# First-chunk start-up: loads split between the SP and ACT queues, with first-chunk gather placement and ReLU order revised

A Trainium2 kernel in raw Bass, reviewed for correctness before it was run.

## The reference

~~~python
import numpy as np
import jax
import jax.numpy as jnp
def _softmax(x, axis=-1):
    return jax.nn.softmax(x, axis=axis)
def _gelu(x):
    return jax.nn.gelu(x, approximate=True)
def _silu(x):
    return jax.nn.silu(x)
def _sigmoid(x):
    return jax.nn.sigmoid(x)
def _layernorm(x, axis=-1, eps=1e-05):
    m = jnp.mean(x, axis=axis, keepdims=True)
    v = jnp.var(x, axis=axis, keepdims=True)
    return (x - m) / jnp.sqrt(v + eps)
def _scatter_add(tgt, idx, src, axis=0):
    return tgt.at[idx].add(src)
def _segment_sum(src, seg, n):
    return jax.ops.segment_sum(src, seg, n)
kernel_name = 'mk_dlrm_tower_d1_rec_r8_291c66'
def setup_inputs(seed: int=0):
    np.random.seed(seed)
    _w = jnp.asarray
    def _rec_inputs():
        import jax
        import jax.numpy as jnp
        _tk = jax.random.key(seed)
        dense_ctx = jax.random.normal(jax.random.fold_in(_tk, 190), (512, 16), jnp.float32)
        ids = jnp.stack([jax.random.randint(jax.random.fold_in(_tk, 200 + f), (512,), 0, v, jnp.int32) for f, v in enumerate([12500, 12500, 1000, 1250, 12500, 125000, 1000, 1250, 1250, 1000, 1250, 1000, 12500, 12500, 12500, 1250, 1000, 12500, 1000, 125000, 12500, 1250, 12500, 125000, 125000, 1250, 1000, 1250, 1000, 1250, 125000, 1250, 12500, 125000, 1000, 1250, 125000, 12500, 12500])], axis=1)
        tbl_0 = 0.05 * jax.random.normal(jax.random.fold_in(_tk, 500 + 0), (12500, 16), jnp.float32)
        tbl_1 = 0.05 * jax.random.normal(jax.random.fold_in(_tk, 500 + 1), (12500, 16), jnp.float32)
        tbl_2 = 0.05 * jax.random.normal(jax.random.fold_in(_tk, 500 + 2), (1000, 16), jnp.float32)
        tbl_3 = 0.05 * jax.random.normal(jax.random.fold_in(_tk, 500 + 3), (1250, 16), jnp.float32)
        tbl_4 = 0.05 * jax.random.normal(jax.random.fold_in(_tk, 500 + 4), (12500, 16), jnp.float32)
        tbl_5 = 0.05 * jax.random.normal(jax.random.fold_in(_tk, 500 + 5), (125000, 16), jnp.float32)
        tbl_6 = 0.05 * jax.random.normal(jax.random.fold_in(_tk, 500 + 6), (1000, 16), jnp.float32)
        tbl_7 = 0.05 * jax.random.normal(jax.random.fold_in(_tk, 500 + 7), (1250, 16), jnp.float32)
        tbl_8 = 0.05 * jax.random.normal(jax.random.fold_in(_tk, 500 + 8), (1250, 16), jnp.float32)
        tbl_9 = 0.05 * jax.random.normal(jax.random.fold_in(_tk, 500 + 9), (1000, 16), jnp.float32)
        tbl_10 = 0.05 * jax.random.normal(jax.random.fold_in(_tk, 500 + 10), (1250, 16), jnp.float32)
        tbl_11 = 0.05 * jax.random.normal(jax.random.fold_in(_tk, 500 + 11), (1000, 16), jnp.float32)
        tbl_12 = 0.05 * jax.random.normal(jax.random.fold_in(_tk, 500 + 12), (12500, 16), jnp.float32)
        tbl_13 = 0.05 * jax.random.normal(jax.random.fold_in(_tk, 500 + 13), (12500, 16), jnp.float32)
        tbl_14 = 0.05 * jax.random.normal(jax.random.fold_in(_tk, 500 + 14), (12500, 16), jnp.float32)
        tbl_15 = 0.05 * jax.random.normal(jax.random.fold_in(_tk, 500 + 15), (1250, 16), jnp.float32)
        tbl_16 = 0.05 * jax.random.normal(jax.random.fold_in(_tk, 500 + 16), (1000, 16), jnp.float32)
        tbl_17 = 0.05 * jax.random.normal(jax.random.fold_in(_tk, 500 + 17), (12500, 16), jnp.float32)
        tbl_18 = 0.05 * jax.random.normal(jax.random.fold_in(_tk, 500 + 18), (1000, 16), jnp.float32)
        tbl_19 = 0.05 * jax.random.normal(jax.random.fold_in(_tk, 500 + 19), (125000, 16), jnp.float32)
        tbl_20 = 0.05 * jax.random.normal(jax.random.fold_in(_tk, 500 + 20), (12500, 16), jnp.float32)
        tbl_21 = 0.05 * jax.random.normal(jax.random.fold_in(_tk, 500 + 21), (1250, 16), jnp.float32)
        tbl_22 = 0.05 * jax.random.normal(jax.random.fold_in(_tk, 500 + 22), (12500, 16), jnp.float32)
        tbl_23 = 0.05 * jax.random.normal(jax.random.fold_in(_tk, 500 + 23), (125000, 16), jnp.float32)
        tbl_24 = 0.05 * jax.random.normal(jax.random.fold_in(_tk, 500 + 24), (125000, 16), jnp.float32)
        tbl_25 = 0.05 * jax.random.normal(jax.random.fold_in(_tk, 500 + 25), (1250, 16), jnp.float32)
        tbl_26 = 0.05 * jax.random.normal(jax.random.fold_in(_tk, 500 + 26), (1000, 16), jnp.float32)
        tbl_27 = 0.05 * jax.random.normal(jax.random.fold_in(_tk, 500 + 27), (1250, 16), jnp.float32)
        tbl_28 = 0.05 * jax.random.normal(jax.random.fold_in(_tk, 500 + 28), (1000, 16), jnp.float32)
        tbl_29 = 0.05 * jax.random.normal(jax.random.fold_in(_tk, 500 + 29), (1250, 16), jnp.float32)
        tbl_30 = 0.05 * jax.random.normal(jax.random.fold_in(_tk, 500 + 30), (125000, 16), jnp.float32)
        tbl_31 = 0.05 * jax.random.normal(jax.random.fold_in(_tk, 500 + 31), (1250, 16), jnp.float32)
        tbl_32 = 0.05 * jax.random.normal(jax.random.fold_in(_tk, 500 + 32), (12500, 16), jnp.float32)
        tbl_33 = 0.05 * jax.random.normal(jax.random.fold_in(_tk, 500 + 33), (125000, 16), jnp.float32)
        tbl_34 = 0.05 * jax.random.normal(jax.random.fold_in(_tk, 500 + 34), (1000, 16), jnp.float32)
        tbl_35 = 0.05 * jax.random.normal(jax.random.fold_in(_tk, 500 + 35), (1250, 16), jnp.float32)
        tbl_36 = 0.05 * jax.random.normal(jax.random.fold_in(_tk, 500 + 36), (125000, 16), jnp.float32)
        tbl_37 = 0.05 * jax.random.normal(jax.random.fold_in(_tk, 500 + 37), (12500, 16), jnp.float32)
        tbl_38 = 0.05 * jax.random.normal(jax.random.fold_in(_tk, 500 + 38), (12500, 16), jnp.float32)
        _rk = jax.random.fold_in(_tk, 7)
        W_top1 = 0.0606339 * jax.random.normal(jax.random.fold_in(_tk, 801), (272, 512), jnp.float32)
        W_top2 = 0.0441942 * jax.random.normal(jax.random.fold_in(_tk, 802), (512, 256), jnp.float32)
        W_top3 = 0.0625 * jax.random.normal(jax.random.fold_in(_tk, 803), (256, 1), jnp.float32)
        b_top1 = jnp.zeros((512,), jnp.float32)
        b_top2 = jnp.zeros((256,), jnp.float32)
        return (dense_ctx, ids, tbl_0, tbl_1, tbl_2, tbl_3, tbl_4, tbl_5, tbl_6, tbl_7, tbl_8, tbl_9, tbl_10, tbl_11, tbl_12, tbl_13, tbl_14, tbl_15, tbl_16, tbl_17, tbl_18, tbl_19, tbl_20, tbl_21, tbl_22, tbl_23, tbl_24, tbl_25, tbl_26, tbl_27, tbl_28, tbl_29, tbl_30, tbl_31, tbl_32, tbl_33, tbl_34, tbl_35, tbl_36, tbl_37, tbl_38, W_top1, b_top1, W_top2, b_top2, W_top3)
    dense_ctx, ids, tbl_0, tbl_1, tbl_2, tbl_3, tbl_4, tbl_5, tbl_6, tbl_7, tbl_8, tbl_9, tbl_10, tbl_11, tbl_12, tbl_13, tbl_14, tbl_15, tbl_16, tbl_17, tbl_18, tbl_19, tbl_20, tbl_21, tbl_22, tbl_23, tbl_24, tbl_25, tbl_26, tbl_27, tbl_28, tbl_29, tbl_30, tbl_31, tbl_32, tbl_33, tbl_34, tbl_35, tbl_36, tbl_37, tbl_38, W_top1, b_top1, W_top2, b_top2, W_top3 = _rec_inputs()
    def _L0_rec_setup():
        import jax, jax.numpy as jnp
        import numpy as np
        B, F0, D = (256, 39, 16)
        LAYER_SIZES = [128, 128, 128]
        key = jax.random.key(seed)
        ks = jax.random.split(key, 1 + 2 * len(LAYER_SIZES))
        inputs = jax.random.normal(ks[0], (B, F0, D), dtype=jnp.float32)
        out = {'inputs': inputs}
        field_nums = [F0]
        for i, size in enumerate(LAYER_SIZES):
            fk = field_nums[-1]
            fan_in = F0 * fk
            scale = np.sqrt(2.0 / (fan_in + size)).astype(np.float32)
            out[f'w{i}'] = jax.random.normal(ks[1 + 2 * i], (F0, fk, size), dtype=jnp.float32) * scale
            out[f'b{i}'] = jnp.zeros((size,), dtype=jnp.float32)
            field_nums.append(size // 2)
        return out
    _L0_rec_all = _L0_rec_setup()
    _L0_rec_in = {k: v for k, v in _L0_rec_all.items() if k in ('w0', 'w1', 'w2', 'b0', 'b1', 'b2')}
    del _L0_rec_all
    return {'dense_ctx': dense_ctx, 'ids': ids, 'tbl_0': tbl_0, 'tbl_1': tbl_1, 'tbl_2': tbl_2, 'tbl_3': tbl_3, 'tbl_4': tbl_4, 'tbl_5': tbl_5, 'tbl_6': tbl_6, 'tbl_7': tbl_7, 'tbl_8': tbl_8, 'tbl_9': tbl_9, 'tbl_10': tbl_10, 'tbl_11': tbl_11, 'tbl_12': tbl_12, 'tbl_13': tbl_13, 'tbl_14': tbl_14, 'tbl_15': tbl_15, 'tbl_16': tbl_16, 'tbl_17': tbl_17, 'tbl_18': tbl_18, 'tbl_19': tbl_19, 'tbl_20': tbl_20, 'tbl_21': tbl_21, 'tbl_22': tbl_22, 'tbl_23': tbl_23, 'tbl_24': tbl_24, 'tbl_25': tbl_25, 'tbl_26': tbl_26, 'tbl_27': tbl_27, 'tbl_28': tbl_28, 'tbl_29': tbl_29, 'tbl_30': tbl_30, 'tbl_31': tbl_31, 'tbl_32': tbl_32, 'tbl_33': tbl_33, 'tbl_34': tbl_34, 'tbl_35': tbl_35, 'tbl_36': tbl_36, 'tbl_37': tbl_37, 'tbl_38': tbl_38, 'W_top1': W_top1, 'b_top1': b_top1, 'W_top2': W_top2, 'b_top2': b_top2, 'W_top3': W_top3, 'L0_rec_w0': _L0_rec_in['w0'], 'L0_rec_w1': _L0_rec_in['w1'], 'L0_rec_w2': _L0_rec_in['w2'], 'L0_rec_b0': _L0_rec_in['b0'], 'L0_rec_b1': _L0_rec_in['b1'], 'L0_rec_b2': _L0_rec_in['b2']}
def reference(dense_ctx, ids, tbl_0, tbl_1, tbl_2, tbl_3, tbl_4, tbl_5, tbl_6, tbl_7, tbl_8, tbl_9, tbl_10, tbl_11, tbl_12, tbl_13, tbl_14, tbl_15, tbl_16, tbl_17, tbl_18, tbl_19, tbl_20, tbl_21, tbl_22, tbl_23, tbl_24, tbl_25, tbl_26, tbl_27, tbl_28, tbl_29, tbl_30, tbl_31, tbl_32, tbl_33, tbl_34, tbl_35, tbl_36, tbl_37, tbl_38, W_top1, b_top1, W_top2, b_top2, W_top3, L0_rec_w0, L0_rec_w1, L0_rec_w2, L0_rec_b0, L0_rec_b1, L0_rec_b2):
    import jax
    import jax.numpy as jnp
    def _L0_rec_ref(inputs, w0, w1, w2, b0, b1, b2):
        import jax, jax.numpy as jnp
        import numpy as np
        B, F0, D = (256, 39, 16)
        LAYER_SIZES = [128, 128, 128]
        x0 = inputs
        xk = inputs
        params = [(w0, b0), (w1, b1), (w2, b2)]
        n_layers = len(params)
        direct = []
        for idx, (W, b) in enumerate(params):
            z = jnp.einsum('bhd,bkd,hks->bsd', x0, xk, W) + b[None, :, None]
            z = jax.nn.relu(z)
            if idx != n_layers - 1:
                half = z.shape[1] // 2
                xk = z[:, :half, :]
                direct.append(z[:, half:, :])
            else:
                direct.append(z)
        logit = jnp.sum(jnp.concatenate(direct, axis=1), axis=-1)
        return logit
    e = jnp.stack([tbl_0[ids[:, 0]], tbl_1[ids[:, 1]], tbl_2[ids[:, 2]], tbl_3[ids[:, 3]], tbl_4[ids[:, 4]], tbl_5[ids[:, 5]], tbl_6[ids[:, 6]], tbl_7[ids[:, 7]], tbl_8[ids[:, 8]], tbl_9[ids[:, 9]], tbl_10[ids[:, 10]], tbl_11[ids[:, 11]], tbl_12[ids[:, 12]], tbl_13[ids[:, 13]], tbl_14[ids[:, 14]], tbl_15[ids[:, 15]], tbl_16[ids[:, 16]], tbl_17[ids[:, 17]], tbl_18[ids[:, 18]], tbl_19[ids[:, 19]], tbl_20[ids[:, 20]], tbl_21[ids[:, 21]], tbl_22[ids[:, 22]], tbl_23[ids[:, 23]], tbl_24[ids[:, 24]], tbl_25[ids[:, 25]], tbl_26[ids[:, 26]], tbl_27[ids[:, 27]], tbl_28[ids[:, 28]], tbl_29[ids[:, 29]], tbl_30[ids[:, 30]], tbl_31[ids[:, 31]], tbl_32[ids[:, 32]], tbl_33[ids[:, 33]], tbl_34[ids[:, 34]], tbl_35[ids[:, 35]], tbl_36[ids[:, 36]], tbl_37[ids[:, 37]], tbl_38[ids[:, 38]]], axis=1)
    z = _L0_rec_ref(e, L0_rec_w0, L0_rec_w1, L0_rec_w2, L0_rec_b0, L0_rec_b1, L0_rec_b2)
    z = z.reshape(z.shape[0], -1)
    h = jnp.concatenate([z, dense_ctx], axis=1)
    h = jnp.maximum(h @ W_top1 + b_top1, 0.0)
    h = jnp.maximum(h @ W_top2 + b_top2, 0.0)
    y = h @ W_top3
    return y
_drawn_inputs = setup_inputs
def setup_inputs(seed=0):
    import zlib
    import numpy as np
    out = dict(_drawn_inputs(seed))
    spreads = {'b_top1': (0.0, 2.0),
     'b_top2': (0.0, 2.0),
     'L0_rec_b0': (0.0, 0.354),
     'L0_rec_b1': (0.0, 0.519),
     'L0_rec_b2': (0.0, 0.8)}
    factors = {'tbl_0': 8.0,
     'tbl_1': 8.0,
     'tbl_2': 8.0,
     'tbl_3': 8.0,
     'tbl_4': 8.0,
     'tbl_5': 8.0,
     'tbl_6': 8.0,
     'tbl_7': 8.0,
     'tbl_8': 8.0,
     'tbl_9': 8.0,
     'tbl_10': 8.0,
     'tbl_11': 8.0,
     'tbl_12': 8.0,
     'tbl_13': 8.0,
     'tbl_14': 8.0,
     'tbl_15': 8.0,
     'tbl_16': 8.0,
     'tbl_17': 8.0,
     'tbl_18': 8.0,
     'tbl_19': 8.0,
     'tbl_20': 8.0,
     'tbl_21': 8.0,
     'tbl_22': 8.0,
     'tbl_23': 8.0,
     'tbl_24': 8.0,
     'tbl_25': 8.0,
     'tbl_26': 8.0,
     'tbl_27': 8.0,
     'tbl_28': 8.0,
     'tbl_29': 8.0,
     'tbl_30': 8.0,
     'tbl_31': 8.0,
     'tbl_32': 8.0,
     'tbl_33': 8.0,
     'tbl_34': 8.0,
     'tbl_35': 8.0,
     'tbl_36': 8.0,
     'tbl_37': 8.0,
     'tbl_38': 8.0,
     'L0_rec_w0': 8.0,
     'L0_rec_w1': 6.314,
     'L0_rec_w2': 4.985,
     'dense_ctx': 8.0}
    for name, (base, spread) in spreads.items():
        noise = np.random.default_rng([zlib.crc32(name.encode()), seed]).standard_normal(out[name].shape)
        drawn = base * np.exp(spread * noise) if base else spread * noise
        out[name] = jnp.asarray(drawn.astype(out[name].dtype))
    for name, factor in factors.items():
        out[name] = (out[name] * factor).astype(out[name].dtype)
    return out
~~~

## The kernel before

This version passed the check below.

~~~python
from contextlib import ExitStack
import numpy as np
import concourse.bass as bass
from concourse import mybir
P = 128
B = 512
F = 39
D = 16
S = 128
HALF = S // 2
DENSE = 16
H1, H2 = 512, 256
CB = 32
N = CB * D
NCH = B // CB
QUAD = 32
FPT = P // QUAD
GAT = -(-F // FPT)
LAST = (F - FPT * (GAT - 1)) * QUAD
GBUF = 3
DELTAS = (F + 1) // 2
DPT = P // F
T0 = -(-DELTAS // DPT)
R0 = DPT * F
R0_LAST = (DPT - (DPT * T0 - DELTAS)) * F
ROWS = F + FPT * (-(-(DELTAS - 1) // FPT))
G0 = -(-T0 // 2)
G1 = GAT
RING = 8
HRING = 4
EARLY = 6
LAST_EARLY = 4
RELU0_AFTER = (2, 2, 4)
PIECES = ((0, 3), (3, 6), (6, 10))
SPLIT = {"L0": (1,), "L2": (1, 3, 6, 8), "L1": (1, 3, 5, 7, 9)}
ON_DVE = {}
FIRST_GATHERS = {("L1", 1): 3, ("L1", 4): 3, ("L1", 7): 4}
GATHERS_AFTER = {("L0", 0): 2, ("L2", 1): 4, ("L1", 2): 2, ("L2", 6): 2}
ALU = mybir.AluOpType
ACT = mybir.ActivationFunctionType
AX = mybir.AxisListType
F32 = mybir.dt.float32
F32R = mybir.dt.float32r
I32 = mybir.dt.int32
def early_of(i):
    return LAST_EARLY if i == NCH - 1 else EARLY
def stages_of(i):
    out = []
    early = early_of(i)
    if i < NCH:
        out.append((i, "L0", range(G0)))
    if i >= 1:
        out.append((i - 1, "L2", range(early)))
    if i < NCH:
        out.append((i, "L1", range(G1)))
    if i >= 1:
        out.append((i - 1, "L2", range(early, G1)))
    return out
def finish_order(kind, gs):
    out = []
    for g in gs:
        if g not in SPLIT[kind]:
            out.append(g)
        if g - 1 in gs and g - 1 in SPLIT[kind]:
            out.append(g - 1)
    if gs[-1] in SPLIT[kind]:
        out.append(gs[-1])
    return out
STAGES = [x for i in range(NCH + 1) for x in stages_of(i)]
ORDER = [(c, kind, g) for c, kind, gs in STAGES for g in gs]
NUMBER = {x: n + 1 for n, x in enumerate(ORDER)}
DONE = {x: n + 1 for n, x in enumerate((c, kind, g) for c, kind, gs in STAGES for g in finish_order(kind, gs))}
SPLITS = [x for x in ORDER if x[2] in SPLIT[x[1]]]
SPLIT_NUMBER = {x: n + 1 for n, x in enumerate(SPLITS)}
POOL_NUMBER = {x: n + 1 for n, x in enumerate(x for x in SPLITS if x[1:] not in ON_DVE)}
DVE_NUMBER = {x: n + 1 for n, x in enumerate(x for x in SPLITS if x[1:] in ON_DVE)}
LOWS_AFTER = {}
for i in range(NCH + 1):
    for c, kind, gs in stages_of(i):
        for g in gs:
            if (c, kind, g) in DVE_NUMBER:
                at = NUMBER[c, kind, g] + ON_DVE[kind, g]
                if i >= NCH - 1:
                    at = min(at, NUMBER[c, kind, gs[-1]])
                LOWS_AFTER.setdefault(at, []).append((c, kind, g))
def slot(c, kind, g):
    return (NUMBER[c, kind, g] - 1) % RING
def split_slot(c, kind, g):
    return (SPLIT_NUMBER[c, kind, g] - 1) % HRING
def shape_of(kind, g):
    if kind == "L0":
        return (R0_LAST, 1) if g == G0 - 1 else (R0, 2)
    return (LAST, 2) if g == G1 - 1 else (P, 2)
def whole(kind):
    return [g for g in range(G1) if g not in SPLIT[kind]]
def gathers_after(i, kind, g):
    return FIRST_GATHERS.get((kind, g), 0) if i == 0 else GATHERS_AFTER.get((kind, g), 0)
def stage_end(c, kind):
    return max(DONE[c, kind, g] for g in range(G0 if kind == "L0" else G1))
def tower_kernel(nc, ids, offsets, table, w0a, w0b, w1, w1_split, w2, w2_split, biases, wt1, bt1, wt2, bt2, wt3, ctxT, out):
    with ExitStack() as ctx:
        def sb(name, shape, dt=F32):
            return ctx.enter_context(nc.sbuf_tensor(name, shape, dt))
        def psum(name, shape, dt=F32):
            return ctx.enter_context(nc.psum_tensor(name, shape, dt))
        def sem(name):
            return ctx.enter_context(nc.semaphore(name))
        ids_sb = sb("ids_sb", [P, NCH, GAT], I32)
        offsets_sb = sb("offsets_sb", [P, GAT], I32)
        index = sb("index", [P, NCH, GAT], I32)
        gat = sb("gat", [P, GBUF, GAT, D])
        x0_dram = nc.dram_tensor("x0_rows", [NCH, ROWS, N], F32, kind="Internal")
        x0base = sb("x0base", [R0, N])
        spread0 = sb("spread0", [P, T0, N])
        spread = sb("spread", [P, 2, G1, N])
        w0_sb = sb("w0_sb", [R0, T0, S])
        w1_sb = sb("w1_sb", [P, 2 * len(whole("L1")), S])
        w2_sb = sb("w2_sb", [P, 2 * len(whole("L2")), S])
        high_w = {k: sb(f"high_w_{k}", [P, 2 * len(SPLIT[k]), S], F32R) for k in SPLIT}
        low_w = {k: sb(f"low_w_{k}", [P, 2 * len(SPLIT[k]), S], F32R) for k in SPLIT}
        wide1, wide2 = 2 * len(SPLIT["L1"]) * S, 2 * len(SPLIT["L2"]) * S
        n1, n2 = -(-wide1 // N), -(-wide2 // N)
        w1_part = spread[:, 1, 0:n1, :].rearrange("p g n -> p (g n)")[:, 0:wide1]
        w2_part = spread[:, 1, n1:n1 + n2, :].rearrange("p g n -> p (g n)")[:, 0:wide2]
        bias_sb = sb("bias_sb", [S, 3])
        prod = sb("prod", [P, RING, 2, N])
        w0_mirror = prod[0:R0, 0, :, :].rearrange("p k n -> p (k n)")[:, 0:T0 * S]
        high = sb("high", [P, HRING, 2, N], F32R)
        low = sb("low", [P, HRING, 2, N], F32R)
        r01 = sb("r01", [P, N])
        r2 = sb("r2", [P, N])
        logit01 = sb("logit01", [P, B])
        logit2 = sb("logit2", [P, B])
        ctx_sb = sb("ctx_sb", [DENSE, B])
        wt1_sb = sb("wt1_sb", [P, 2, H1])
        wt1c_sb = sb("wt1c_sb", [DENSE, H1])
        bt1_sb = sb("bt1_sb", [P, H1 // P])
        wt2_sb = sb("wt2_sb", [P, H1 // P, H2])
        bt2_sb = sb("bt2_sb", [P, H2 // P])
        wt3_sb = sb("wt3_sb", [P, H2 // P])
        y_sb = sb("y_sb", [1, B])
        h1 = spread0[:, 0:H1 // P, :]
        h2 = spread0[:, H1 // P:H1 // P + H2 // P, :]
        base = psum("base", [P, N])
        x1 = psum("x1", [P, 2, N])
        x2 = psum("x2", [P, 2, N])
        z0 = psum("z0", [P, N])
        z1 = psum("z1", [P, N])
        z2 = psum("z2", [P, N])
        h1_sum = (z0, x1[:, 0, :], x1[:, 1, :], base)
        h2_sum = (z1, x2[:, 0, :])
        ids_in = sem("ids_in")
        index_ready = sem("index_ready")
        w0_in = sem("w0_in")
        w1_in = sem("w1_in")
        w2_in = sem("w2_in")
        bias_in = sem("bias_in")
        top_in = sem("top_in")
        gathered = [sem(f"gathered{b}") for b in range(GBUF)]
        x0_stored = [sem(f"x0_stored{b}") for b in range(2)]
        base_in = sem("base_in")
        base_ready = sem("base_ready")
        spread0_first = sem("spread0_first")
        spread0_in = sem("spread0_in")
        spread_in = [[sem(f"spread_in{p}_{b}") for b in range(2)] for p in range(len(PIECES))]
        w0_folded = sem("w0_folded")
        high_w_ready = sem("high_w_ready")
        low_w_ready = sem("low_w_ready")
        prod_done = sem("prod_done")
        high_ready = sem("high_ready")
        pool_low = sem("pool_low")
        dve_low = sem("dve_low")
        mm_done = sem("mm_done")
        x1_ready = sem("x1_ready")
        x2_ready = sem("x2_ready")
        r0_ready = sem("r0_ready")
        r1_ready = sem("r1_ready")
        r2_ready = sem("r2_ready")
        summed01 = sem("summed01")
        summed2 = sem("summed2")
        h1_done = sem("h1_done")
        h1_ready = sem("h1_ready")
        h2_done = sem("h2_done")
        h2_ready = sem("h2_ready")
        y_done = sem("y_done")
        y_ready = sem("y_ready")
        out_written = sem("out_written")
        block = ctx.enter_context(nc.Block())
        @block.sync
        def _(sp):
            def store_x0(c):
                sp.wait_ge(gathered[c % GBUF], 16 * GAT * (c // GBUF + 1))
                done = x0_stored[c % 2]
                first = x0_dram[c, 0:1, 0:1]
                full = GAT - 1
                sp.dma_start(bass.AP(first.tensor, first.offset, [[D, P], [FPT * N, full], [1, D]]),
                             gat[:, c % GBUF, 0:full, :]).then_inc(done, 16)
                tail = x0_dram[c, FPT * full:FPT * full + 1, 0:1]
                sp.dma_start(bass.AP(tail.tensor, tail.offset, [[D, LAST], [1, D]]),
                             gat[0:LAST, c % GBUF, full, :]).then_inc(done, 16)
                again = x0_dram[c, F:F + 1, 0:1]
                many = (ROWS - F) // FPT
                sp.dma_start(bass.AP(again.tensor, again.offset, [[D, P], [FPT * N, many], [1, D]]),
                             gat[:, c % GBUF, 0:many, :]).then_inc(done, 16)
            def load_base(c):
                sp.wait_ge(x0_stored[c % 2], 48 * (c // 2 + 1))
                if c >= 1:
                    sp.wait_ge(base_ready, c)
                row = x0_dram[c, 0:1, 0:1]
                for j in range(DPT):
                    sp.dma_start(x0base[j * F:(j + 1) * F, :], bass.AP(row.tensor, row.offset, [[N, F], [1, N]])
                                 ).then_inc(base_in, 16)
            def load_spread0(c, at, end, done):
                if c >= 1:
                    sp.wait_ge(prod_done, NUMBER[c - 1, "L0", G0 - 1])
                for j in range(DPT):
                    many = min(end, DELTAS - j * T0) - at
                    row = x0_dram[c, j * T0 + at:j * T0 + at + 1, 0:1]
                    src = bass.AP(row.tensor, row.offset, [[N, F], [1, many * N]])
                    sp.dma_start(spread0[j * F:(j + 1) * F, at:at + many, :].rearrange("p t n -> p (t n)"), src
                                 ).then_inc(done, 16)
            def load_spread(c, p):
                at, end = PIECES[p]
                if c == 1 and p == 0:
                    sp.wait_ge(low_w_ready, 3)
                if c >= 2:
                    sp.wait_ge(prod_done, NUMBER[c - 2, "L2", end - 1])
                for q in range(FPT):
                    many = min(end, F - q * G1) - at
                    row = x0_dram[c, q * G1 + at:q * G1 + at + 1, 0:1]
                    src = bass.AP(row.tensor, row.offset, [[0, QUAD], [1, many * N]])
                    sp.dma_start(spread[q * QUAD:(q + 1) * QUAD, c % 2, at:at + many, :].rearrange("p g n -> p (g n)"),
                                 src).then_inc(spread_in[p][c % 2], 16)
            sp.dma_start(ids_sb[:, :, :], ids).then_inc(ids_in, 16)
            sp.dma_start(offsets_sb[:, :], offsets).then_inc(ids_in, 16)
            sp.dma_start(w0_sb[:, :, :], w0a).then_inc(w0_in, 16)
            sp.dma_start(w0_mirror, w0b).then_inc(w0_in, 16)
            sp.dma_start(bias_sb[:, :], biases).then_inc(bias_in, 16)
            sp.dma_start(w1_part, w1_split).then_inc(w1_in, 16)
            sp.dma_start(w2_part, w2_split).then_inc(w2_in, 16)
            sp.dma_start(w1_sb[:, :, :], w1).then_inc(w1_in, 16)
            sp.dma_start(w2_sb[:, :, :], w2).then_inc(w2_in, 16)
            store_x0(0)
            load_base(0)
            load_spread0(0, 0, 2, spread0_first)
            load_spread0(0, 2, T0, spread0_in)
            for p in range(len(PIECES)):
                load_spread(0, p)
            store_x0(1)
            load_base(1)
            load_spread0(1, 0, T0, spread0_in)
            for p in range(len(PIECES)):
                load_spread(1, p)
            sp.dma_start(wt1_sb[:, :, :], wt1[0:2 * P, :].rearrange("(t p) n -> p t n", p=P)).then_inc(top_in, 16)
            sp.dma_start(wt1c_sb[:, :], wt1[2 * P:, :]).then_inc(top_in, 16)
            sp.dma_start(bt1_sb[:, :], bt1).then_inc(top_in, 16)
            sp.dma_start(wt2_sb[:, :, :], wt2.rearrange("(t p) n -> p t n", p=P)).then_inc(top_in, 16)
            sp.dma_start(bt2_sb[:, :], bt2).then_inc(top_in, 16)
            sp.dma_start(wt3_sb[:, :], wt3).then_inc(top_in, 16)
            sp.dma_start(ctx_sb[:, :], ctxT).then_inc(top_in, 16)
            store_x0(2)
            for i in range(1, NCH - 1):
                load_base(i + 1)
                load_spread0(i + 1, 0, T0, spread0_in)
                for p in range(len(PIECES)):
                    load_spread(i + 1, p)
                if i + 2 < NCH:
                    store_x0(i + 2)
            sp.wait_ge(y_ready, 1)
            sp.dma_start(out.rearrange("b o -> o b"), y_sb[:, :]).then_inc(out_written, 16)
            sp.wait_ge(out_written, 16)
        @block.gpsimd
        def _(pool):
            def gather(c, j):
                if j == 0 and c >= GBUF:
                    old = c - GBUF
                    pool.wait_ge(x0_stored[old % 2], 48 * (old // 2 + 1))
                rows = LAST if j == GAT - 1 else P
                pool.indirect_dma_start(
                    out=gat[0:rows, c % GBUF, j, :], out_offset=None, in_=table,
                    in_offset=bass.IndirectOffsetOnAxis(ap=index[0:rows, c, j:j + 1], axis=0),
                ).then_inc(gathered[c % GBUF], 16)
            def take_low(c, kind, g):
                pool.wait_ge(high_ready, SPLIT_NUMBER[c, kind, g])
                rows, k = shape_of(kind, g)
                h = split_slot(c, kind, g)
                pool.tensor_tensor(low[0:rows, h, 0:k, :], prod[0:rows, slot(c, kind, g), 0:k, :],
                                   high[0:rows, h, 0:k, :].bitcast(F32), ALU.subtract).then_inc(pool_low, 1)
            pool.wait_ge(ids_in, 32)
            pool.tensor_tensor(index[:, :, :], ids_sb[:, :, :],
                               offsets_sb[:, :].unsqueeze(1).to_broadcast([P, NCH, GAT]), ALU.add
                               ).then_inc(index_ready, 1)
            pool.wait_ge(index_ready, 1)
            for c in range(2):
                for j in range(GAT):
                    gather(c, j)
            for i in range(NCH + 1):
                ahead = [(i + 2, j) for j in range(GAT)] if i + 2 < NCH else []
                for c, kind, gs in stages_of(i):
                    for g in gs:
                        if (c, kind, g) in POOL_NUMBER:
                            take_low(c, kind, g)
                        for _ in range(gathers_after(i, kind, g)):
                            if ahead:
                                gather(*ahead.pop(0))
                assert not ahead
        @block.scalar
        def _(act):
            def split_weights(kind, rows, w):
                act.activation(high_w[kind][0:rows, :, :].rearrange("p t s -> p (t s)"), w, ACT.Copy
                               ).then_inc(high_w_ready, 1)
            def take_base(c):
                act.wait_ge(base_in, 16 * DPT * (c + 1))
                if c >= 1:
                    act.wait_ge(prod_done, NUMBER[c - 1, "L0", G0 - 1])
                act.activation(base[0:R0, :], x0base[:, :], ACT.Copy).then_inc(base_ready, 1)
            def take_high(c, kind, g):
                n = SPLIT_NUMBER[c, kind, g]
                act.wait_ge(prod_done, NUMBER[c, kind, g])
                if n > HRING:
                    act.wait_ge(mm_done, DONE[SPLITS[n - 1 - HRING]])
                rows, k = shape_of(kind, g)
                act.activation(high[0:rows, split_slot(c, kind, g), 0:k, :],
                               prod[0:rows, slot(c, kind, g), 0:k, :], ACT.Copy).then_inc(high_ready, 1)
            def copies(to, z, layer, tile, ready):
                if tile == 0:
                    parts = [(0, HALF, 0), (HALF, S, 0)]
                else:
                    parts = [(q * QUAD, (q + 1) * QUAD, (q + 1) % 2 * QUAD) for q in range(FPT)]
                for at, end, k in parts:
                    act.activation(to[at:end, tile, :], z[k:k + end - at, :], ACT.Relu,
                                   bias=bias_sb[k:k + end - at, layer:layer + 1]).then_inc(ready, 1)
            def relu0(c, part):
                if part == 0:
                    act.wait_ge(mm_done, stage_end(c, "L0"))
                    if c >= 1:
                        act.wait_ge(prod_done, NUMBER[c - 1, "L1", G1 - 1])
                if part < 2:
                    copies(x1, z0, 0, part, x1_ready)
                    return
                if c >= 1:
                    act.wait_ge(summed01, c)
                act.activation(r01[0:HALF, :], z0[HALF:S, :], ACT.Relu,
                               bias=bias_sb[HALF:S, 0:1]).then_inc(r0_ready, 1)
            def relu1(c, part):
                if part == 0:
                    act.wait_ge(mm_done, stage_end(c, "L1"))
                    if c >= 1:
                        act.wait_ge(prod_done, NUMBER[c - 1, "L2", G1 - 1])
                if part < 2:
                    copies(x2, z1, 1, part, x2_ready)
                    return
                act.activation(r01[HALF:S, :], z1[HALF:S, :], ACT.Relu,
                               bias=bias_sb[HALF:S, 1:2]).then_inc(r1_ready, 1)
            def relu2(c):
                act.wait_ge(mm_done, stage_end(c, "L2"))
                if c >= 1:
                    act.wait_ge(summed2, c)
                act.activation(r2[:, :], z2[:, :], ACT.Relu, bias=bias_sb[:, 2:3]).then_inc(r2_ready, 1)
            act.wait_ge(w0_folded, 1)
            split_weights("L0", R0, w0_sb[:, 2 * SPLIT["L0"][0]:2 * SPLIT["L0"][0] + 2, :].rearrange("p t s -> p (t s)"))
            act.wait_ge(w1_in, 32)
            split_weights("L1", P, w1_part)
            act.wait_ge(w2_in, 32)
            split_weights("L2", P, w2_part)
            act.wait_ge(bias_in, 16)
            take_base(0)
            for i in range(NCH + 1):
                if i >= 1:
                    for part in range(3):
                        relu1(i - 1, part)
                if i == NCH:
                    relu2(NCH - 2)
                for c, kind, gs in stages_of(i):
                    for g in gs:
                        if (c, kind, g) in SPLIT_NUMBER:
                            take_high(c, kind, g)
                        if kind == "L0" and g == G0 - 1 and i >= 2:
                            relu2(i - 2)
                        if kind == "L2" and i < NCH:
                            for part in range(3):
                                if g == RELU0_AFTER[part]:
                                    relu0(i, part)
                        if kind == "L1" and g == 3 and i + 1 < NCH:
                            take_base(i + 1)
                    if kind == "L0" and i == 0:
                        for part in range(3):
                            relu0(i, part)
            relu2(NCH - 1)
            act.wait_ge(top_in, 16 * 7)
            for m in range(H1 // P):
                act.wait_ge(h1_done, m + 1)
                act.activation(h1[:, m, :], h1_sum[m][:, :], ACT.Relu,
                               bias=bt1_sb[:, m:m + 1]).then_inc(h1_ready, 1)
            for m in range(H2 // P):
                act.wait_ge(h2_done, m + 1)
                act.activation(h2[:, m, :], h2_sum[m][:, :], ACT.Relu,
                               bias=bt2_sb[:, m:m + 1]).then_inc(h2_ready, 1)
            act.wait_ge(y_done, 1)
            act.activation(y_sb[:, :], z0[0:1, :], ACT.Copy).then_inc(y_ready, 1)
        @block.vector
        def _(dve):
            def free_slot(c, kind, g):
                n = NUMBER[c, kind, g] - RING
                if n < 1:
                    return
                old = ORDER[n - 1]
                if old in DVE_NUMBER:
                    dve.wait_ge(dve_low, DVE_NUMBER[old])
                elif old in POOL_NUMBER:
                    dve.wait_ge(pool_low, POOL_NUMBER[old])
                else:
                    dve.wait_ge(mm_done, DONE[old])
            def product0(c, g):
                if g == 0:
                    dve.wait_ge(base_ready, c + 1)
                    if c == 0:
                        dve.wait_ge(spread0_first, 16 * DPT)
                    else:
                        dve.wait_ge(spread0_in, 16 * DPT * (c + 1))
                if c == 0 and g == 1:
                    dve.wait_ge(spread0_in, 16 * DPT)
                free_slot(c, "L0", g)
                rows, k = shape_of("L0", g)
                dve.tensor_tensor(prod[0:rows, slot(c, "L0", g), 0:k, :], spread0[0:rows, 2 * g:2 * g + k, :],
                                  base[0:rows, :].unsqueeze(1).to_broadcast([rows, k, N]),
                                  ALU.mult).then_inc(prod_done, 1)
            def product(c, kind, g):
                x, ready = (x1, x1_ready) if kind == "L1" else (x2, x2_ready)
                if g == 0:
                    dve.wait_ge(ready, (2 + FPT) * (c + 1))
                for p, (at, _) in enumerate(PIECES):
                    if g == at and kind == "L1":
                        dve.wait_ge(spread_in[p][c % 2], 16 * FPT * (c // 2 + 1))
                free_slot(c, kind, g)
                rows, k = shape_of(kind, g)
                dve.tensor_tensor(prod[0:rows, slot(c, kind, g), :, :],
                                  spread[0:rows, c % 2, g, :].unsqueeze(1).to_broadcast([rows, k, N]),
                                  x[0:rows, :, :], ALU.mult).then_inc(prod_done, 1)
            def sum01(c):
                dve.wait_ge(r0_ready, c + 1)
                dve.wait_ge(r1_ready, c + 1)
                dve.tensor_reduce(logit01[:, c * CB:(c + 1) * CB], r01[:, :].rearrange("p (b d) -> p b d", d=D),
                                  AX.X, ALU.add).then_inc(summed01, 1)
            def sum2(c):
                dve.wait_ge(r2_ready, c + 1)
                dve.tensor_reduce(logit2[:, c * CB:(c + 1) * CB], r2[:, :].rearrange("p (b d) -> p b d", d=D),
                                  AX.X, ALU.add).then_inc(summed2, 1)
            def take_low(c, kind, g):
                dve.wait_ge(high_ready, SPLIT_NUMBER[c, kind, g])
                rows, k = shape_of(kind, g)
                h = split_slot(c, kind, g)
                dve.tensor_tensor(low[0:rows, h, 0:k, :], prod[0:rows, slot(c, kind, g), 0:k, :],
                                  high[0:rows, h, 0:k, :].bitcast(F32), ALU.subtract).then_inc(dve_low, 1)
            def split_weights(kind, rows, w, done):
                dve.wait_ge(high_w_ready, done)
                dve.tensor_tensor(low_w[kind][0:rows, :, :].rearrange("p t s -> p (t s)"), w,
                                  high_w[kind][0:rows, :, :].rearrange("p t s -> p (t s)").bitcast(F32),
                                  ALU.subtract).then_inc(low_w_ready, 1)
            dve.wait_ge(w0_in, 32)
            w0_all = w0_sb[:, :, :].rearrange("p t s -> p (t s)")
            dve.tensor_tensor(w0_all, w0_all, w0_mirror, ALU.add).then_inc(w0_folded, 1)
            split_weights("L0", R0, w0_sb[:, 2 * SPLIT["L0"][0]:2 * SPLIT["L0"][0] + 2, :].rearrange("p t s -> p (t s)"), 1)
            split_weights("L1", P, w1_part, 2)
            split_weights("L2", P, w2_part, 3)
            for i in range(NCH + 1):
                for c, kind, gs in stages_of(i):
                    for g in gs:
                        if kind == "L0":
                            product0(c, g)
                        else:
                            product(c, kind, g)
                        for x in LOWS_AFTER.get(NUMBER[c, kind, g], ()):
                            take_low(*x)
                        if kind == "L2" and g == 1:
                            sum01(c)
                        if kind == "L2" and g == 3 and c >= 1:
                            sum2(c - 1)
            sum2(NCH - 1)
        @block.tensor
        def _(pe):
            def sum_whole(c, kind, g, closes):
                z, w = {"L0": (z0, w0_sb), "L1": (z1, w1_sb), "L2": (z2, w2_sb)}[kind]
                at = 2 * g if kind == "L0" else 2 * whole(kind).index(g)
                rows, k = shape_of(kind, g)
                pe.wait_ge(prod_done, NUMBER[c, kind, g])
                for j in range(k):
                    last = pe.matmul(z[:, :], w[0:rows, at + j, :], prod[0:rows, slot(c, kind, g), j, :],
                                     start=g == 0 and j == 0, stop=closes and j == k - 1)
                last.then_inc(mm_done, 1)
            def sum_high(c, kind, g):
                z = {"L0": z0, "L1": z1, "L2": z2}[kind]
                at = 2 * SPLIT[kind].index(g)
                rows, k = shape_of(kind, g)
                h = split_slot(c, kind, g)
                pe.wait_ge(high_ready, SPLIT_NUMBER[c, kind, g])
                for j in range(k):
                    for v in (high_w, low_w):
                        pe.matmul(z[:, :], v[kind][0:rows, at + j, :], high[0:rows, h, j, :],
                                  start=g == 0 and j == 0 and v is high_w, stop=False)
            def sum_low(c, kind, g, closes):
                z = {"L0": z0, "L1": z1, "L2": z2}[kind]
                at = 2 * SPLIT[kind].index(g)
                rows, k = shape_of(kind, g)
                h = split_slot(c, kind, g)
                if (c, kind, g) in POOL_NUMBER:
                    pe.wait_ge(pool_low, POOL_NUMBER[c, kind, g])
                else:
                    pe.wait_ge(dve_low, DVE_NUMBER[c, kind, g])
                for j in range(k):
                    last = pe.matmul(z[:, :], high_w[kind][0:rows, at + j, :], low[0:rows, h, j, :],
                                     start=False, stop=closes and j == k - 1)
                last.then_inc(mm_done, 1)
            def sum_stage(c, kind, gs):
                closing = stage_end(c, kind)
                if gs[0] == 0 and c >= 1:
                    pe.wait_ge({"L0": r0_ready, "L1": r1_ready, "L2": r2_ready}[kind], c)
                for g in gs:
                    if g in SPLIT[kind]:
                        sum_high(c, kind, g)
                    else:
                        sum_whole(c, kind, g, DONE[c, kind, g] == closing)
                    if g - 1 in gs and g - 1 in SPLIT[kind]:
                        sum_low(c, kind, g - 1, DONE[c, kind, g - 1] == closing)
                if gs[-1] in SPLIT[kind]:
                    sum_low(c, kind, gs[-1], DONE[c, kind, gs[-1]] == closing)
            pe.wait_ge(w1_in, 32)
            pe.wait_ge(w2_in, 32)
            pe.wait_ge(low_w_ready, 3)
            for i in range(NCH):
                for c, kind, gs in stages_of(i):
                    sum_stage(c, kind, gs)
            pe.wait_ge(top_in, 16 * 7)
            pe.wait_ge(r0_ready, NCH)
            for m in range(H1 // P):
                pe.matmul(h1_sum[m][:, :], wt1c_sb[:, m * P:(m + 1) * P], ctx_sb[:, :], start=True, stop=False)
            for c, kind, gs in stages_of(NCH):
                sum_stage(c, kind, gs)
            pe.wait_ge(summed01, NCH)
            for m in range(H1 // P):
                pe.matmul(h1_sum[m][:, :], wt1_sb[:, 0, m * P:(m + 1) * P], logit01[:, :], start=False, stop=False)
            pe.wait_ge(summed2, NCH)
            for m in range(H1 // P):
                pe.matmul(h1_sum[m][:, :], wt1_sb[:, 1, m * P:(m + 1) * P], logit2[:, :],
                          start=False, stop=True).then_inc(h1_done, 1)
            for m in range(H2 // P):
                for k in range(H1 // P):
                    if m == 0:
                        pe.wait_ge(h1_ready, k + 1)
                    last = pe.matmul(h2_sum[m][:, :], wt2_sb[:, k, m * P:(m + 1) * P], h1[:, k, :],
                                     start=(k == 0), stop=(k == H1 // P - 1))
                last.then_inc(h2_done, 1)
            for k in range(H2 // P):
                pe.wait_ge(h2_ready, k + 1)
                last = pe.matmul(z0[0:1, :], wt3_sb[:, k:k + 1], h2[:, k, :],
                                 start=(k == 0), stop=(k == H2 // P - 1))
            last.then_inc(y_done, 1)
def layer_rows(w, gs):
    full = np.zeros((FPT * G1, 2, QUAD, S), w.dtype)
    full[:F] = w.reshape(F, 2, QUAD, S)
    full = full.reshape(FPT, G1, 2, QUAD, S)
    rows = np.stack([np.stack([full[q, :, (q + tile) % 2] for q in range(FPT)]) for tile in range(2)])
    return rows.transpose(1, 3, 2, 0, 4)[:, :, list(gs)].reshape(P, 2 * len(gs) * S)
def first_rows(w, second, first):
    full = np.zeros((T0 * DPT, F, S), w.dtype)
    full[:DELTAS] = w[first, second]
    return full.reshape(DPT, T0, F, S).transpose(0, 2, 1, 3).reshape(R0, T0 * S)
def kernel(**inputs):
    import concourse.bacc as bacc
    from concourse.bass_utils import run_bass_kernel_spmd
    a = {k: np.asarray(v) for k, v in inputs.items()}
    fields = np.arange(F)
    h_of = np.tile(fields, (DELTAS, 1))
    k_of = np.stack([(fields + d) % F for d in range(DELTAS)])
    w0 = a["L0_rec_w0"]
    w0b = first_rows(w0, h_of, k_of).reshape(DPT, F, T0, S).copy()
    w0b[0, :, 0, :] = 0
    starts = np.cumsum([0] + [a[f"tbl_{f}"].shape[0] for f in range(F)])[:F]
    ids = np.zeros((NCH, CB, GAT * FPT), np.int32)
    ids[:, :, :F] = a["ids"].reshape(NCH, CB, F)
    offsets = np.zeros(GAT * FPT, np.int32)
    offsets[:F] = starts
    arrays = {
        "ids": ids.reshape(NCH, CB, GAT, FPT).transpose(3, 1, 0, 2).reshape(P, NCH * GAT),
        "offsets": np.repeat(offsets.reshape(GAT, FPT).T, QUAD, axis=0),
        "table": np.concatenate([a[f"tbl_{f}"] for f in range(F)], axis=0),
        "w0a": first_rows(w0, k_of, h_of),
        "w0b": w0b.reshape(R0, T0 * S),
        "w1": layer_rows(a["L0_rec_w1"], whole("L1")),
        "w1_split": layer_rows(a["L0_rec_w1"], SPLIT["L1"]),
        "w2": layer_rows(a["L0_rec_w2"], whole("L2")),
        "w2_split": layer_rows(a["L0_rec_w2"], SPLIT["L2"]),
        "biases": np.stack([a["L0_rec_b0"], a["L0_rec_b1"], a["L0_rec_b2"]], axis=1),
        "wt1": a["W_top1"],
        "bt1": a["b_top1"].reshape(-1, P).T,
        "wt2": a["W_top2"],
        "bt2": a["b_top2"].reshape(-1, P).T,
        "wt3": a["W_top3"].reshape(-1, P).T,
        "ctxT": a["dense_ctx"].T,
    }
    arrays = {f"{k}_dram": np.ascontiguousarray(v) for k, v in arrays.items()}
    nc = bacc.Bacc("TRN2", target_bir_lowering=False, num_devices=1)
    ap = {k: nc.dram_tensor(k, v.shape, mybir.dt.from_np(v.dtype), kind="ExternalInput").ap()
          for k, v in arrays.items()}
    out = nc.dram_tensor("out_dram", (B, 1), F32, kind="ExternalOutput").ap()
    tower_kernel(nc, *[ap[f"{k}_dram"] for k in ("ids", "offsets", "table", "w0a", "w0b", "w1", "w1_split", "w2",
                                                 "w2_split", "biases",
                                                 "wt1", "bt1", "wt2", "bt2", "wt3", "ctxT")], out)
    r = run_bass_kernel_spmd(nc, [arrays], core_ids=[0])
    return r.results[0]["out_dram"]
~~~

## The change

The change shortens the kernel's start. The first chunk's base, spread0 and spread loads are shared between the SP and ACT queues, and spread0 arrives in three cuts with a semaphore each, so that the first products can begin as soon as their own cut is in. The gathers of chunk 2 move to two places in the first chunk's Pool work. The ReLU of chunk 0's second layer moves behind chunk 1's first high-part copy, so that this copy is not held back.

~~~diff
--- before.py
+++ after.py
@@ -33,9 +33,10 @@
 RELU0_AFTER = (2, 2, 4)
 PIECES = ((0, 3), (3, 6), (6, 10))
 SPLIT = {"L0": (1,), "L2": (1, 3, 6, 8), "L1": (1, 3, 5, 7, 9)}
 ON_DVE = {}
-FIRST_GATHERS = {("L1", 1): 3, ("L1", 4): 3, ("L1", 7): 4}
+FIRST_GATHERS = {("L0", 1): 7, ("L1", 9): 3}
+FIRST_CUTS = ((0, 2), (2, 4), (4, T0))
 GATHERS_AFTER = {("L0", 0): 2, ("L2", 1): 4, ("L1", 2): 2, ("L2", 6): 2}
 ALU = mybir.AluOpType
 ACT = mybir.ActivationFunctionType
 AX = mybir.AxisListType
@@ -159,9 +160,9 @@
         gathered = [sem(f"gathered{b}") for b in range(GBUF)]
         x0_stored = [sem(f"x0_stored{b}") for b in range(2)]
         base_in = sem("base_in")
         base_ready = sem("base_ready")
-        spread0_first = sem("spread0_first")
+        spread0_first = [sem(f"spread0_first{n}") for n in range(len(FIRST_CUTS))]
         spread0_in = sem("spread0_in")
         spread_in = [[sem(f"spread_in{p}_{b}") for b in range(2)] for p in range(len(PIECES))]
         w0_folded = sem("w0_folded")
         high_w_ready = sem("high_w_ready")
@@ -201,32 +202,32 @@
                 again = x0_dram[c, F:F + 1, 0:1]
                 many = (ROWS - F) // FPT
                 sp.dma_start(bass.AP(again.tensor, again.offset, [[D, P], [FPT * N, many], [1, D]]),
                              gat[:, c % GBUF, 0:many, :]).then_inc(done, 16)
-            def load_base(c):
+            def load_base(c, js=range(DPT)):
                 sp.wait_ge(x0_stored[c % 2], 48 * (c // 2 + 1))
                 if c >= 1:
                     sp.wait_ge(base_ready, c)
                 row = x0_dram[c, 0:1, 0:1]
-                for j in range(DPT):
+                for j in js:
                     sp.dma_start(x0base[j * F:(j + 1) * F, :], bass.AP(row.tensor, row.offset, [[N, F], [1, N]])
                                  ).then_inc(base_in, 16)
-            def load_spread0(c, at, end, done):
+            def load_spread0(c, at, end, done, js=range(DPT)):
                 if c >= 1:
                     sp.wait_ge(prod_done, NUMBER[c - 1, "L0", G0 - 1])
-                for j in range(DPT):
+                for j in js:
                     many = min(end, DELTAS - j * T0) - at
                     row = x0_dram[c, j * T0 + at:j * T0 + at + 1, 0:1]
                     src = bass.AP(row.tensor, row.offset, [[N, F], [1, many * N]])
                     sp.dma_start(spread0[j * F:(j + 1) * F, at:at + many, :].rearrange("p t n -> p (t n)"), src
                                  ).then_inc(done, 16)
-            def load_spread(c, p):
+            def load_spread(c, p, qs=range(FPT)):
                 at, end = PIECES[p]
                 if c == 1 and p == 0:
                     sp.wait_ge(low_w_ready, 3)
                 if c >= 2:
                     sp.wait_ge(prod_done, NUMBER[c - 2, "L2", end - 1])
-                for q in range(FPT):
+                for q in qs:
                     many = min(end, F - q * G1) - at
                     row = x0_dram[c, q * G1 + at:q * G1 + at + 1, 0:1]
                     src = bass.AP(row.tensor, row.offset, [[0, QUAD], [1, many * N]])
                     sp.dma_start(spread[q * QUAD:(q + 1) * QUAD, c % 2, at:at + many, :].rearrange("p g n -> p (g n)"),
@@ -240,13 +241,13 @@
             sp.dma_start(w2_part, w2_split).then_inc(w2_in, 16)
             sp.dma_start(w1_sb[:, :, :], w1).then_inc(w1_in, 16)
             sp.dma_start(w2_sb[:, :, :], w2).then_inc(w2_in, 16)
             store_x0(0)
-            load_base(0)
-            load_spread0(0, 0, 2, spread0_first)
-            load_spread0(0, 2, T0, spread0_in)
+            load_base(0, (0, 1))
+            for n, (at, end) in enumerate(FIRST_CUTS):
+                load_spread0(0, at, end, spread0_first[n], (0, 1))
             for p in range(len(PIECES)):
-                load_spread(0, p)
+                load_spread(0, p, (0, 1))
             store_x0(1)
             load_base(1)
             load_spread0(1, 0, T0, spread0_in)
             for p in range(len(PIECES)):
@@ -308,8 +309,28 @@
         def _(act):
             def split_weights(kind, rows, w):
                 act.activation(high_w[kind][0:rows, :, :].rearrange("p t s -> p (t s)"), w, ACT.Copy
                                ).then_inc(high_w_ready, 1)
+            def load_first():
+                act.wait_ge(x0_stored[0], 48)
+                j = DPT - 1
+                row = x0_dram[0, 0:1, 0:1]
+                act.dma_start(x0base[j * F:(j + 1) * F, :], bass.AP(row.tensor, row.offset, [[N, F], [1, N]])
+                              ).then_inc(base_in, 16)
+                for n, (at, end) in enumerate(FIRST_CUTS):
+                    many = min(end, DELTAS - j * T0) - at
+                    row = x0_dram[0, j * T0 + at:j * T0 + at + 1, 0:1]
+                    src = bass.AP(row.tensor, row.offset, [[N, F], [1, many * N]])
+                    act.dma_start(spread0[j * F:(j + 1) * F, at:at + many, :].rearrange("p t n -> p (t n)"), src
+                                  ).then_inc(spread0_first[n], 16)
+            def load_first_spread():
+                for p, (at, end) in enumerate(PIECES):
+                    for q in (2, 3):
+                        many = min(end, F - q * G1) - at
+                        row = x0_dram[0, q * G1 + at:q * G1 + at + 1, 0:1]
+                        src = bass.AP(row.tensor, row.offset, [[0, QUAD], [1, many * N]])
+                        act.dma_start(spread[q * QUAD:(q + 1) * QUAD, 0, at:at + many, :].rearrange("p g n -> p (g n)"),
+                                      src).then_inc(spread_in[p][0], 16)
             def take_base(c):
                 act.wait_ge(base_in, 16 * DPT * (c + 1))
                 if c >= 1:
                     act.wait_ge(prod_done, NUMBER[c - 1, "L0", G0 - 1])
@@ -363,19 +384,24 @@
             split_weights("L1", P, w1_part)
             act.wait_ge(w2_in, 32)
             split_weights("L2", P, w2_part)
             act.wait_ge(bias_in, 16)
+            load_first()
             take_base(0)
+            load_first_spread()
             for i in range(NCH + 1):
-                if i >= 1:
+                if i >= 2:
                     for part in range(3):
                         relu1(i - 1, part)
                 if i == NCH:
                     relu2(NCH - 2)
                 for c, kind, gs in stages_of(i):
                     for g in gs:
                         if (c, kind, g) in SPLIT_NUMBER:
                             take_high(c, kind, g)
+                        if i == 1 and kind == "L0" and g == 1:
+                            for part in range(3):
+                                relu1(0, part)
                         if kind == "L0" and g == G0 - 1 and i >= 2:
                             relu2(i - 2)
                         if kind == "L2" and i < NCH:
                             for part in range(3):
@@ -413,14 +439,13 @@
                     dve.wait_ge(mm_done, DONE[old])
             def product0(c, g):
                 if g == 0:
                     dve.wait_ge(base_ready, c + 1)
-                    if c == 0:
-                        dve.wait_ge(spread0_first, 16 * DPT)
-                    else:
-                        dve.wait_ge(spread0_in, 16 * DPT * (c + 1))
-                if c == 0 and g == 1:
-                    dve.wait_ge(spread0_in, 16 * DPT)
+                    if c >= 1:
+                        dve.wait_ge(spread0_in, 16 * DPT * c)
+                for n, (at, _) in enumerate(FIRST_CUTS):
+                    if c == 0 and 2 * g == at:
+                        dve.wait_ge(spread0_first[n], 16 * DPT)
                 free_slot(c, "L0", g)
                 rows, k = shape_of("L0", g)
                 dve.tensor_tensor(prod[0:rows, slot(c, "L0", g), 0:k, :], spread0[0:rows, 2 * g:2 * g + k, :],
                                   base[0:rows, :].unsqueeze(1).to_broadcast([rows, k, N]),
~~~

## The check

The check is the build for the chip, then a run in the instruction-level simulator with its race detector on. The run must end, and the outputs must be finite and agree with the reference within bounds. The ways it can end:

A. it passes
B. a data race: two accesses to the same memory (SBUF, PSUM or DRAM) that nothing orders, a PSUM bank conflict among them
C. a semaphore race: a wait that different increments can meet, or an increment or clear that is not ordered with a wait and can change what the wait sees
D. deadlock or hang: instructions wait on each other for ever, whether the build finds the cycle, the simulator stops, or the run times out
E. NaN or inf turns up in an output or on the way
F. wrong values: finite, but they differ from the reference by more than the check allows
G. a read of memory that was never written or still holds another tile's data, or an access out of bounds
H. the build refuses the kernel: no space, an operand or instruction that the hardware rules do not allow, or a check of the builder such as low-precision accumulation
I. the chip stops the program with an error

## The review, before the run

**Semaphores now fed from two queues (riskiest).**
- `base_in`: SP issues j = 0, 1 and ACT issues j = 2, so chunk 0 gives 48. `take_base(0)` waits `16 * DPT * (c + 1)` = 48, which needs all three. `load_base(1)` adds nothing before `sp.wait_ge(base_ready, c)`, so no later increment can stand in for an earlier one.
- `spread0_first[n]`: two SP loads and one ACT load give 48 per cut. DVE waits 48 at 2g = 0, 2, 4, that is g = 0, 1, 2. Group 3 reads slot 6, which lies in cut (4, 7) and was already awaited at g = 2.
- `spread_in[p][0]`: q = 0, 1 on SP and q = 2, 3 on ACT give 64, and the wait is `16 * FPT * (c // 2 + 1)` = 64. Chunk 2 adds to it only after `prod_done` reaches `NUMBER[0, "L2", end - 1]`, which follows DVE's wait.
- `spread0_in`: chunk 0 no longer touches it. Loads of chunks 1 to c sum to 48c, and the new wait is `16 * DPT * c`. Each next load follows the last L0 product of the chunk before.

**ACT's reads of `x0_dram`.** `act.wait_ge(x0_stored[0], 48)` covers all three stores of chunk 0. `store_x0(2)` uses the same semaphore, but SP issues it only after its own wait for 48, so the first 48 can come only from chunk 0.

**Coverage and indices.** For j = 2 there are 20 − 14 = 6 deltas, so the cuts have 2, 2 and 2 slots. Slot 6 of rows 78–116 stays unwritten, and group 3 reads only `R0_LAST` = 78 rows. The highest DRAM row read is 14 + 5 + 38 = 57, below `ROWS` = 59. For q = 3 the last piece has 3 slots, and group 9 reads only 96 rows. No DMA size can become negative.

**Reuse.** `spread0` is reloaded for chunk 1 after `prod_done` 4, by which time DVE has waited on every cut from both queues. `x0base` is reloaded after `base_ready` 1. ACT writes only buffer 0 of `spread`; the staged split weights lie in buffer 1, still guarded by `low_w_ready` 3.

**Moved `relu1(0)` (least trusted place).** ACT now runs `take_high(1, "L0", 1)` first. This is split number 7, using high slot 2, last held by split 3, (0, L1, 3). The explicit `mm_done` wait on `DONE[SPLITS[n - 1 - HRING]]` covers that reuse, and PE's low matmul there had itself waited for `pool_low`, so Pool's read is finished too.

For a cycle, `take_high` would have to need `relu1(0)`. It needs product 16, whose ring slot comes from number 8, (0, L1, 3), released by Pool. Product 15 needs number 7, `base_ready` 2 (issued by ACT during chunk 0's L1) and `spread0_in` 48. None of these needs x2 or r01. The first consumer of x2 is product 19, and `take_high(0, "L2", 1)` follows `relu1(0)` on ACT.

PE's chunk-1 L0 writes z0 while ACT reads z1, so there is no bank clash. z1 is rewritten only after `r1_ready` 1. Iterations i ≥ 2 call `relu1(i - 1)` as before, so each chunk gets it exactly once.

**Gathers.** 7 + 3 = 10 satisfies `assert not ahead`. Chunk 2 uses fresh buffer 2, so it has no reuse wait. The last three follow `take_low(0, "L1", 9)`. SP stalls in `store_x0(2)` until then, but by that point it has issued every load of chunks 0 and 1, so no cycle closes.

**Start-up order.** ACT waits for `x0_stored[0]`, which needs Pool's first gathers and SP only. `load_first_spread` has no waits. SP's `load_base(1)` needs `take_base(0)`, which needs ACT's own earlier DMA. That is acyclic.

**Build and numerics.** Two extra semaphores and no new SBUF or PSUM are used. The ACT DMAs are plain fp32 copies, which the Trainium skill's "DMA: Bandwidth & Descriptors" assigns to SP or ACT. The arithmetic is unchanged.

Chances: A 93%, B 2%, C 2%, D 1%, E 0.3%, F 0.5%, G 0.5%, H 0.5%, I 0.2%.

Forecast: A

## The result

The version passed the check. It also gave the right result on a Trainium2 chip.

## An earlier try

An earlier version of this change failed with a data race:

~~~text
PsumBankConflict: PSUM bank conflict (core 0): Activation READ(z0) and the earlier DVE READ(z0) both use PSUM bank 5, partitions 0-31, and nothing orders them: the earlier instruction is DVE instruction #12 and engine Activation is only synchronized with DVE instructions through #8. Two engines may not access one 2048-byte PSUM bank within the same 32-partition quadrant at the same time, reads included and whether or not their bytes overlap (here partitions 0-31 on DVE and 0-63 on Activation): the bank is one single-ported RAM per partition and the hardware does not arbitrate. On trn2 the NEFF runs to completion and NRT reports TRAINIUM_NC_ERROR_TYPE_PSUM_COLLISION (NRT_EXEC_COMPLETED_WITH_ERR, code 1004), a colliding read can return corrupted data and a colliding Activation or DVE write is mostly dropped; measured for every pairing of a PE write, an Activation read or write and a DVE read or write in one block, clean across quadrants and across banks. Order the two with a semaphore wait, or put them on different banks. (neuron-cc's scheduler fences such pairs, in a pass concourse does not run; Tile serializes the accesses to each PSUM bank.)
[cut]
~~~

From that version to this one:

~~~diff
--- before.py
+++ after.py
@@ -356,8 +356,6 @@
                     act.wait_ge(mm_done, stage_end(c, "L0"))
                     if c >= 1:
                         act.wait_ge(prod_done, NUMBER[c - 1, "L1", G1 - 1])
-                if c == 0 and part == 1:
-                    return
                 if part < 2:
                     copies(x1, z0, 0, part, x1_ready)
                     return
@@ -464,13 +462,6 @@
                 dve.tensor_tensor(prod[0:rows, slot(c, kind, g), :, :],
                                   spread[0:rows, c % 2, g, :].unsqueeze(1).to_broadcast([rows, k, N]),
                                   x[0:rows, :, :], ALU.mult).then_inc(prod_done, 1)
-            def first_copies():
-                dve.wait_ge(bias_in, 16)
-                dve.wait_ge(mm_done, stage_end(0, "L0"))
-                for q in range(FPT):
-                    k = (q + 1) % 2 * QUAD
-                    dve.tensor_scalar(x1[q * QUAD:(q + 1) * QUAD, 1, :], z0[k:k + QUAD, :],
-                                      bias_sb[k:k + QUAD, 0:1], 0.0, ALU.add, ALU.max).then_inc(x1_ready, 1)
             def sum01(c):
                 dve.wait_ge(r0_ready, c + 1)
                 dve.wait_ge(r1_ready, c + 1)
@@ -510,8 +501,6 @@
                             sum01(c)
                         if kind == "L2" and g == 3 and c >= 1:
                             sum2(c - 1)
-                    if i == 0 and kind == "L0":
-                        first_copies()
             sum2(NCH - 1)
         @block.tensor
         def _(pe):
~~~

## Which parts matter

Each of these was run through the same check:

- the change without its part at lines 312 to 369 (from `def take_base(c):`) of the kernel before: deadlocked ("DeadlockException: Deadlock detected! / simulate(): machine quiescent with 52 timeline(s) still parked — deadlock: /   core 0 I-1336: parked on SemWait { wait: SyncWait { sync_type: semaphore, id: 112, ant_name: Some("base_in"), wait_mode: sem_ge_imm, wait_value: Some(48), wait_reg: None }, receive_overhead_ns: 8 }")

## Why

**`base_in`, now fed from two queues.** SP's `load_base(0, (0, 1))` raises it by 32 and ACT's `load_first()` adds 16 for j = 2. `take_base(0)` waits `16 * DPT * (c + 1)` = 48, so it needs all three loads. Three DMAs share one semaphore here. That is safe because the wait is for the whole sum, and SP's `load_base(1)` adds nothing until `sp.wait_ge(base_ready, c)` passes with c = 1.

The run without the ACT part decides this place. In ACT's code the wait on `base_in` stands before the instruction that raises `base_ready`. In SP's code `load_base(0, (0, 1))` comes first, and the wait on `base_ready` inside `load_base(1)` comes later. Without ACT's load the count stops at 32. ACT waits for 48, the next increments lie behind SP's wait, and that wait needs ACT. The tool shows a waiter on `base_in` with `wait_value: Some(48)`. That SP is parked on `base_ready` follows from the code and is not in the message.

**`spread0_first` and `spread_in`.** Each cut gets two SP loads and one ACT load, 48, and DVE waits 48 at g = 0, 1, 2. Each piece of chunk 0 gets two loads from each queue, 64, which equals DVE's wait. Because DVE waits for full counts before its products, SP's later wait on `prod_done` also orders SP's reloads after ACT's DMAs. A wait for SP's share alone would let DVE read rows still being written. A cut starting at an odd slot would never match `2 * g == at` and would go without a wait. Neither slip was run.

**`spread0_in`.** Chunk 0 no longer adds to it, so the wait became `16 * DPT * c`. The old `(c + 1)` would make chunk 1 wait for 96 with 48 coming, while the next load needs chunk 1's last L0 product: a hang (not run).

**z0 in PSUM.** The earlier try had DVE's `first_copies()` read z0 beside ACT's `copies`. Both waited for `mm_done`, which put each after PE but not after the other. DVE's instructions count out as one fold, three weight splits, four L0 products, then four copies. Number 12 is therefore q = 3, reading partitions 0-31, and number 8 is the last L0 product, which matches the message. ACT reads 0-63. The Trainium skill's PSUM page says that reads against reads collide too. Now ACT makes all six copies in its own program order, PE rewrites z0 only after `r0_ready`, and x1 still gets the six increments that DVE expects, `(2 + FPT) * (c + 1)`.

**Moved `relu1(0)`.** ACT first does `take_high(1, "L0", 1)`, which waits for product 16. Its ring slot came from number 8, freed by Pool, and its high slot from split 3, guarded by the `mm_done` wait. Product 15 needs `base_ready` 2, raised during chunk 0's L1. None of this needs x2. Had the move gone past `take_high(0, "L2", 1)`, ACT would wait for a product that needs x2, which only `relu1(0)` fills (not run).

**Gathers.** 7 + 3 = 10 meets `assert not ahead`. Chunk 2 writes a fresh buffer, so no wait is needed.

The evidence does not settle whether the start became faster. The run without the ACT part removed the loads together with one edit of the ReLU move (`if i >= 2:`, line 369 of the kernel before; the inserted `relu1(0, part)` calls lie past its range), and ACT stopped at `take_base(0)`, before the loop, so it tests neither `spread0_first`, `spread_in` nor the move.

## On a chip

This version also gave the right result on a Trainium2 chip, so for that run nothing is left open about the values. A simulator pass alone leaves open how DMAs from two queues actually land. The Trainium skill's "DMA: Bandwidth & Descriptors" says that only the full count means landed data, and the code waits for full counts everywhere it touches these loads.

## The review in hindsight

The forecast was right. The deciding step was counting each split semaphore across both queues: "SP issues j = 0, 1 and ACT issues j = 2, so chunk 0 gives 48", together with "no later increment can stand in for an earlier one". The run without the ACT part confirms that count, since `take_base(0)` stays parked at 48 without ACT's load.

The review also followed the reload of `spread0` back through DVE's waits on "every cut from both queues", which is what orders SP's later writes after ACT's DMAs. The walk through product 16, ring number 8 and split 3 closed the moved `relu1(0)`. No run above tests that walk by itself, but each step in it matches the code. There is no real flaw to name.

## What to carry to other kernels

When loads that share a semaphore are split between two issuing queues, add up the increments of both queues against every wait, and check that the next round's increments start only after that wait has passed or after their own issuer has waited for the same full count. Recompute the waits of any semaphore that lost a contributor. When work on a PSUM tile moves to a second engine and both engines touch the same bank within the same 32-partition quadrant, order the two engines against each other even if both only read: a shared wait on the matmul does not do it.
